# A change to a kernel

A Trainium2 kernel in raw Bass. Each change is traced through the code before it is run; then its result is given, and at the end why.

## The inputs

From the reference program:

~~~python
kernel_name = 'mk_adaln_ffn_d1_seqx_r2_5ca7ce'
_drawn_inputs = setup_inputs
def setup_inputs(seed: int=0):
    np.random.seed(seed)
    _w = jnp.asarray
    def _rec_inputs():
        import jax
        import jax.numpy as jnp
        _rk = jax.random.key(seed)
        x = -7.109e-05 + 0.9999 * jax.random.normal(jax.random.fold_in(_rk, 1), (32, 128, 2048), jnp.float32)
        _lenS = 128 - jax.random.randint(jax.random.fold_in(_rk, 7), (32,), 0, max(1, 128 // 4) + 1, jnp.int32)
        _lenS2 = 128 - jax.random.randint(jax.random.fold_in(_rk, 8), (32,), 0, max(1, 128 // 4) + 1, jnp.int32)
        itok_B_0_30 = jax.random.randint(jax.random.fold_in(_rk, 11), (32,), 0, 31, jnp.int32)
        return (x, itok_B_0_30)
    x, itok_B_0_30 = _rec_inputs()
    def _L0_cond_setup():
        import jax, jax.numpy as jnp
        import numpy as np
        B, C, D, T, S = (64, 128, 128, 2048, 32)
        key = jax.random.key(seed)
        k1, k2, k3 = jax.random.split(key, 3)
        x = jax.random.normal(k1, (B, C, T), dtype=jnp.float32)
        subjects = jax.random.randint(k2, (B,), 0, S, dtype=jnp.int64)
        weights = jax.random.normal(k3, (S, C, D), dtype=jnp.float32) * (1.0 / np.sqrt(C))
        return {'x': x, 'subjects': subjects, 'weights': weights}
    _L0_cond_all = _L0_cond_setup()
    _L0_cond_in = {k: v for k, v in _L0_cond_all.items() if k in ('weights',)}
    del _L0_cond_all
    def _L0_ffn_setup():
        import jax, jax.numpy as jnp
        import numpy as np
        BATCH, TOK, DIM, OUT = (4, 1024, 2048, 2048)
        E, R, TOP_K = (8, 16, 2)
        SCALING = 16.0 / R
        key = jax.random.key(seed)
        ks = jax.random.split(key, 6)
        return {'x': jax.random.normal(ks[0], (BATCH, TOK, DIM), dtype=jnp.float32), 'W_base': jax.random.normal(ks[1], (OUT, DIM), dtype=jnp.float32) / np.sqrt(DIM), 'b_base': jax.random.normal(ks[2], (OUT,), dtype=jnp.float32) * 0.01, 'W_gate': jax.random.normal(ks[3], (E, DIM), dtype=jnp.float32) * 0.01, 'A': jax.random.normal(ks[4], (E, R, DIM), dtype=jnp.float32) / np.sqrt(DIM), 'B': jax.random.normal(ks[5], (OUT, OUT // OUT * R * 0 + R), dtype=jnp.float32)[None].repeat(E, 0) * 0.0 + jax.random.normal(ks[5], (E, OUT, R), dtype=jnp.float32) * 0.02}
    _L0_ffn_all = _L0_ffn_setup()
    _L0_ffn_in = {k: v for k, v in _L0_ffn_all.items() if k in ('W_base', 'b_base', 'W_gate', 'A', 'B')}
    del _L0_ffn_all
    return {'x': x, 'itok_B_0_30': itok_B_0_30, 'L0_cond_weights': _L0_cond_in['weights'], 'L0_ffn_W_base': _L0_ffn_in['W_base'], 'L0_ffn_b_base': _L0_ffn_in['b_base'], 'L0_ffn_W_gate': _L0_ffn_in['W_gate'], 'L0_ffn_A': _L0_ffn_in['A'], 'L0_ffn_B': _L0_ffn_in['B']}
def setup_inputs(seed=0):
    import zlib
    import numpy as np
    out = dict(_drawn_inputs(seed))
    spreads = {}
    factors = {'L0_ffn_b_base': 8.0}
    for name, (base, spread) in spreads.items():
        noise = np.random.default_rng([zlib.crc32(name.encode()), seed]).standard_normal(out[name].shape)
        drawn = base * np.exp(spread * noise) if base else spread * noise
        out[name] = jnp.asarray(drawn.astype(out[name].dtype))
    for name, factor in factors.items():
        out[name] = (out[name] * factor).astype(out[name].dtype)
    return out
~~~

## The kernel

This version passes the check below. Parts that the changes do not touch are left out, as marked.

~~~python
from contextlib import ExitStack
import concourse.bass as bass
from concourse import mybir
P = 128
NB = 32
T = 2048
O = 2048
KC = T // P
OC = 512
NOC = O // OC
E, R = 8, 16
ER = E * R
HW = ER + E
GK = OC // P
NG = KC // GK
NW = O // P
SCALING = 16.0 / R
TOP = 2.0 ** 14
EXP_MASK = 0x7F800000
TINY = 2.0 ** -60
Y_DOWN = 2.0 ** -22
Y_UNIT = 2.0 ** -6
ALU = mybir.AluOpType
ACT = mybir.ActivationFunctionType
# ... lines 25 to 29 left out
AX_X = mybir.AxisListType.X
RMAX = bass.bass_isa.ReduceOp.max
GROUP_A = NG
GROUP_B = 2 * NG
GROUP_W = 3 * NG
SPLIT_W = 2 * NG
FILL_A, FILL_G, FILL_GT, FILL_W, FILL_B = range(5)
ROWS_A, ROWS_G, ROWS_W, ROWS_B = range(4)
def group_y(b):
    return b * NG + (GROUP_W + NG * NW - NG)
def split_y(b):
    return b * NG + (SPLIT_W + NG * NW - NG)
def adaln_ffn_kernel(nc, x, idx, w_cond, w_base, b_base, w_gate, a_lora, b_lora, out):
    with ExitStack() as ctx:
        def sb(name, shape, dt=F32):
            return ctx.enter_context(nc.sbuf_tensor(name, shape, dt))
        def bank(name):
            return ctx.enter_context(nc.psum_tensor(name, [P, OC], F32))
        def sem(name):
            return ctx.enter_context(nc.semaphore(name))
        WT = sb("WT", [P, 2, KC, O], F16)
        AT = sb("AT", [P, 2, KC, HW], F16)
        BT = sb("BT", [P, 2, O], F16)
        inv_w = sb("inv_w", [P, O], BF16)
# ... lines 54 to 56 left out
        X = [sb("x_even", [P, T]), sb("x_odd", [P, T])]
        XP = sb("x_parts", [P, 2, T], F16)
        Y = sb("y_parts", [P, 2, KC, P], F16)
        WC = sb("w_cond", [P, P])
        WCP = sb("w_cond_parts", [P, 2, P], F16)
# ... lines 62 to 73 left out
        amax_all = sb("amax_all", [P, 2])
        clamped = sb("clamped", [P, 2])
        pow2 = sb("pow2", [P, 2])
        rpow2 = sb("rpow2", [P, 2])
        xw_scale = sb("xw_scale", [P, 2])
        y_inv = sb("y_inv", [P, 2])
        row_max = sb("row_max", [P, 1])
        row_clamped = sb("row_clamped", [P, 1])
        row_pow2 = sb("row_pow2", [P, 1])
        row_rpow2 = sb("row_rpow2", [P, 1])
        b_scale = sb("b_scale", [P, 1])
        neg_max = sb("neg_max", [P, 1])
        shifted = sb("shifted", [P, E])
# ... lines 87 to 89 left out
        first = sb("first", [P, 1])
# ... lines 91 to 107 left out
        tr = [bank("tr0"), bank("tr1")]
        ring = tr + [acc[1], delta[1]]
        h_ps = bank("h_ps")
        small = bank("small")
        xp_f32 = XP[:, :, :].rearrange("p s t -> p (s t)").bitcast(F32)
        stage = [X[1][:, :], bias[:, :], spare[:, :], xp_f32]
        STAGE_A, STAGE_G, STAGE_B, STAGE_BJ = range(4)
        STAGE_BT = STAGE_B
        idx_in = sem("idx_in")
        x_in = [sem("x_even_in"), sem("x_odd_in")]
        w_in = sem("w_in")
        stage_in = [sem(f"stage{i}_in") for i in range(4)]
        bias_in = sem("bias_in")
        out_done = [sem("out_even_done"), sem("out_odd_done")]
        consts = sem("consts")
        pool_chain = sem("pool_chain")
        amax_ready = sem("amax_ready")
        amax_shared = sem("amax_shared")
        xw_scale_ready = sem("xw_scale_ready")
        xw_hi = sem("xw_hi")
        xw_parts = sem("xw_parts")
        bias_added = sem("bias_added")
        rows_scale = sem("rows_scale")
        tr_filled = sem("tr_filled")
        tr_hi = sem("tr_hi")
        tr_emptied = sem("tr_emptied")
        small_filled = sem("small_filled")
        small_hi = sem("small_hi")
        small_emptied = sem("small_emptied")
        b_reordered = sem("b_reordered")
        bt_copied = sem("bt_copied")
# ... lines 139 to 151 left out
        rows_w = w_base.rearrange("(n p) t -> n p t", p=P)
        a_rows = a_lora.rearrange("e r t -> (e r) t")
        b_rows = b_lora.rearrange("e (p j) r -> p e (j r)", p=P)
        bias_row = b_base.rearrange("(a o) -> a o", a=1).to_broadcast([P, O])
        NJ = O // P
        b_staged = stage[STAGE_B].rearrange("p (e j r) -> p e j r", e=E, j=NJ)
        b_columns = stage[STAGE_BJ].rearrange("p (j e r) -> p e j r", e=E, j=NJ)
        def chunks(banks, j):
            return banks[j % len(banks)][:, :].rearrange("p (k n) -> p k n", k=GK)
        block = ctx.enter_context(nc.Block())
        @block.sync
        def _(sp):
            def load_xw(b, par):
                sp.dma_start(X[par][:, :], x[bass.ds(b, 1)].rearrange("a p t -> p (a t)")).then_inc(x_in[par], 16)
                row = sp.value_load(idx_sb[0:1, bass.ds(b, 1)], min_val=0, max_val=w_cond.shape[0] - 1)
                if not (isinstance(b, int) and b == 0):
                    sp.wait_ge(xw_parts, b)
                sp.dma_start(WC[:, :], w_cond[bass.ds(row, 1)].rearrange("a c d -> c (a d)")).then_inc(w_in, 16)
            def store(b, par):
                for oc in range(NOC):
                    sp.wait_ge(finished, b * NOC + (oc + 1))
                    sp.dma_start(out[bass.ds(b, 1), :, oc * OC:(oc + 1) * OC].rearrange("a p t -> p (a t)"),
                                 X[par][:, oc * OC:(oc + 1) * OC]).then_inc(out_done[par], 16)
            sp.dma_start(idx_sb[:, :], idx.rearrange("(a b) -> a b", a=1)).then_inc(idx_in, 16)
            sp.wait_ge(idx_in, 16)
            load_xw(0, 0)
            sp.dma_start(stage[STAGE_A], a_rows).then_inc(stage_in[STAGE_A], 16)
            sp.dma_start(stage[STAGE_G][0:E, :], w_gate).then_inc(stage_in[STAGE_G], 16)
            sp.dma_start(stage[STAGE_B].rearrange("p (e n) -> p e n", e=E), b_rows).then_inc(stage_in[STAGE_B], 16)
            for r in range(4):
                if r == 0:
                    sp.wait_ge(tr_filled, GROUP_A + NG)
                elif r == 1:
                    sp.wait_ge(small_filled, FILL_GT + 1)
                elif r == 2:
                    sp.wait_ge(bt_parts, 1)
                else:
                    sp.wait_ge(tr_filled, GROUP_B + NG)
                sp.dma_start(stage[r], rows_w[r]).then_inc(stage_in[r], 16)
            with sp.Fori(1, NW // 4) as q:
                for s in range(4):
                    sp.wait_ge(tr_filled, q * (4 * NG) + (GROUP_W + NG * (s - 3)))
                    sp.dma_start(stage[s], rows_w[bass.ds(q * 4 + s, 1)].rearrange("a p t -> p (a t)")
                                 ).then_inc(stage_in[s], 16)
            sp.wait_ge(tr_filled, GROUP_W + NG * (NW - 3))
            load_xw(1, 1)
            sp.wait_ge(tr_filled, GROUP_W + NG * (NW - 2))
            sp.dma_start(bias[:, :], bias_row).then_inc(bias_in, 16)
            sp.wait_ge(bias_added, 1)
            store(0, 0)
            sp.wait_ge(out_done[0], 16 * NOC)
            load_xw(2, 0)
            with sp.Fori(0, (NB - 4) // 2) as i:
                for b, par, n in ((i * 2 + 1, 1, i), (i * 2 + 2, 0, i + 1)):
                    store(b, par)
                    sp.wait_ge(out_done[par], (n + 1) * (16 * NOC))
                    load_xw(b + 2, par)
            store(NB - 3, 1)
            sp.wait_ge(out_done[1], 16 * NOC * (NB // 2 - 1))
            load_xw(NB - 1, 1)
            store(NB - 2, 0)
            store(NB - 1, 1)
            for par in range(2):
                sp.wait_ge(out_done[par], 16 * NOC * NB // 2)
        @block.gpsimd
        def _(pool):
            nc.gpsimd.memset(ident[:, :], 0.0).then_inc(pool_chain, 1)
            pool.wait_ge(pool_chain, 1)
            nc.gpsimd.affine_select(out=ident[:, :], in_=ident[:, :], compare_op=ALU.not_equal, fill=1.0, base=0,
                                    pattern=[[-1, P]], channel_multiplier=1).then_inc(consts, 1)
            for e in range(E):
                nc.gpsimd.memset(iota_m8[:, e:e + 1], float(e - E)).then_inc(consts, 1)
            nc.gpsimd.memset(ones[:, :], 1.0).then_inc(consts, 1)
            def share_maxima(b):
                pool.wait_ge(amax_ready, b + 1)
                nc.gpsimd.tensor_tensor(wait_taker[:, :], amax[:, :], ones[:, 0:2], ALU.mult)
                nc.gpsimd.partition_all_reduce(amax_all[:, :], amax[:, :], P, RMAX).then_inc(amax_shared, 1)
            def add_bias(par):
                nc.gpsimd.tensor_tensor(X[par][:, :], X[par][:, :], bias[:, :], ALU.add).then_inc(bias_added, 1)
            pool.wait_ge(consts, E + 2)
            share_maxima(0)
            pool.wait_ge(stage_in[STAGE_B], 16)
            pool.wait_ge(tr_filled, NG)
            nc.gpsimd.tensor_copy(b_columns, b_staged).then_inc(b_reordered, 1)
            share_maxima(1)
            pool.wait_ge(bias_in, 16)
            pool.wait_ge(finished, NOC)
            add_bias(0)
            pool.wait_ge(xw_parts, 2)
            add_bias(1)
            with pool.Fori(0, (NB - 2) // 2) as i:
                for b, par in ((i * 2 + 2, 0), (i * 2 + 3, 1)):
                    share_maxima(b)
                    pool.wait_ge(xw_parts, b + 1)
                    add_bias(par)
        @block.scalar
        def _(act):
            def split_x_hi(b, par):
                act.wait_ge(xw_scale_ready, b + 1)
                nc.scalar.activation(XP[:, 0, :], X[par][:, :], ACT.Copy, scale=xw_scale[:, 0:1])
                nc.scalar.activation(WCP[:, 0, :], WC[:, :], ACT.Copy, scale=xw_scale[:, 1:2]).then_inc(xw_hi, 1)
            def split_y_hi(group, banks, j):
                act.wait_ge(tr_filled, group + j + 1)
                nc.scalar.activation(Y[:, 0, GK * j:GK * (j + 1), :], chunks(banks, j),
                                     ACT.Copy, scale=Y_DOWN).then_inc(tr_hi, 1)
            def copy_scales(fill, dst):
                act.wait_ge(small_filled, fill + 1)
                nc.scalar.copy(dst, small[:, 0:dst.shape[1]]).then_inc(small_emptied, 1)
            def split_w_hi(r, group):
                for j in range(NG):
                    act.wait_ge(tr_filled, group + j + 1)
                    nc.scalar.activation(WT[:, 0, GK * j:GK * (j + 1), bass.ds(r * P, P)],
                                         chunks(ring, j), ACT.Copy).then_inc(tr_hi, 1)
            def exp_row(b):
                act.wait_ge(shifted_ready, b + 1)
                nc.scalar.activation(exps[:, :], shifted[:, :], ACT.Exp, accum_out=exp_sum[:, :]).then_inc(exps_ready, 1)
            def split_hwT_hi(b):
                act.wait_ge(hwT_filled, b + 1)
                nc.scalar.activation(hwT[:, 0, :], small[:, 0:P], ACT.Copy).then_inc(hwT_hi, 1)
            split_x_hi(0, 0)
            for j in range(NG):
                split_y_hi(0, ring, j)
            copy_scales(FILL_A, inv_ag[:, 0:ER])
            for j in range(NG):
                act.wait_ge(tr_filled, GROUP_A + j + 1)
                nc.scalar.activation(AT[:, 0, GK * j:GK * (j + 1), 0:ER], chunks(ring, j), ACT.Copy).then_inc(tr_hi, 1)
            copy_scales(FILL_G, inv_ag[:, ER:HW])
            act.wait_ge(small_filled, FILL_GT + 1)
            nc.scalar.activation(AT[:, 0, :, ER:HW], small[:, 0:KC * E].rearrange("p (k e) -> p k e", k=KC),
                                 ACT.Copy).then_inc(small_hi, 1)
            bt_cols = stage[STAGE_BT].rearrange("q (p j) -> q j p", j=NJ)
            for j in range(NG):
                act.wait_ge(tr_filled, GROUP_B + j + 1)
                nc.scalar.copy(bt_cols[:, GK * j:GK * (j + 1), :], chunks(ring, j)).then_inc(bt_copied, 1)
            copy_scales(FILL_W, inv_w[:, 0:P])
            split_w_hi(0, GROUP_W)
            act.wait_ge(rows_scale, ROWS_B + 1)
            nc.scalar.activation(BT[:, 0, :], stage[STAGE_BT], ACT.Copy, scale=b_scale[:, 0:1]).then_inc(bt_hi, 1)
            copy_scales(FILL_B, inv_b[:, :])
            exp_row(0)
            for r in range(1, 4):
                if r == 2:
                    split_hwT_hi(0)
                copy_scales(FILL_W + 1 + r, inv_w[:, r * P:(r + 1) * P])
                split_w_hi(r, GROUP_W + NG * r)
            with act.Fori(1, NW // 4) as q:
                for s in range(4):
                    r = q * 4 + s
                    copy_scales(r + (FILL_W + 1), inv_w[:, bass.ds(r * P, P)])
                    split_w_hi(r, r * NG + GROUP_W)
            split_x_hi(1, 1)
            for j in range(NG):
                split_y_hi(group_y(1), tr, j)
            def period(b, par):
                exp_row(b)
                split_hwT_hi(b)
                split_x_hi(b + 1, 1 - par)
                for j in range(NG):
                    split_y_hi(group_y(b + 1), tr, j)
# ... lines 311 to 316 left out
        def _(dve):
            chain = {"base": 0, "n": 0}
            def link(ins):
                chain["n"] += 1
                ins.then_inc(dve_chain, 1)
                dve.wait_ge(dve_chain, chain["base"] + chain["n"])
            def power_of_two(dst, src, clamped):
                link(nc.vector.tensor_scalar(clamped, src, TINY, None, ALU.max))
                link(nc.vector.tensor_scalar(dst.bitcast(U32), clamped.bitcast(U32), EXP_MASK, None, ALU.bitwise_and))
            def find_x_maxima(b, par, n):
                dve.wait_ge(x_in[par], 16 * (n + 1))
                nc.vector.tensor_reduce(amax[:, 0:1], X[par][:, :], AX_X, ALU.max, apply_absolute_value=True)
                dve.wait_ge(w_in, 16 * (b + 1))
                nc.vector.tensor_reduce(amax[:, 1:2], WC[:, :], AX_X, ALU.max,
                                        apply_absolute_value=True).then_inc(amax_ready, 1)
            def scale_x(b, par):
                dve.wait_ge(amax_shared, b + 1)
                power_of_two(pow2[:, :], amax_all[:, :], clamped[:, :])
                link(nc.vector.reciprocal(rpow2[:, :], pow2[:, :]))
                nc.vector.tensor_scalar(xw_scale[:, :], rpow2[:, :], TOP, None, ALU.mult).then_inc(xw_scale_ready, 1)
                link(nc.vector.scalar_tensor_tensor(out=y_inv[:, par:par + 1], in0=pow2[:, 0:1], scalar=Y_UNIT,
                                                    in1=pow2[:, 1:2], op0=ALU.mult, op1=ALU.mult))
            def split_x_lo(b, par):
                dve.wait_ge(xw_hi, b + 1)
                nc.vector.scalar_tensor_tensor(out=XP[:, 1, :], in0=X[par][:, :], scalar=xw_scale[:, 0:1],
                                               in1=XP[:, 0, :], op0=ALU.mult, op1=ALU.subtract)
                nc.vector.scalar_tensor_tensor(out=WCP[:, 1, :], in0=WC[:, :], scalar=xw_scale[:, 1:2],
                                               in1=WCP[:, 0, :], op0=ALU.mult, op1=ALU.subtract).then_inc(xw_parts, 1)
            def split_lo(hi, dst, dst_hi, src, down=1.0):
                dve.wait_ge(tr_hi, hi + 1)
                nc.vector.scalar_tensor_tensor(out=dst, in0=src, scalar=down, in1=dst_hi,
                                               op0=ALU.mult, op1=ALU.subtract).then_inc(tr_emptied, 1)
            def split_y_lo(hi, banks, j):
                ks = slice(GK * j, GK * (j + 1))
                split_lo(hi + j, Y[:, 1, ks, :], Y[:, 0, ks, :], chunks(banks, j), Y_DOWN)
            def split_w_lo(r, hi):
                for j in range(NG):
                    ks = slice(GK * j, GK * (j + 1))
                    split_lo(hi + j, WT[:, 1, ks, bass.ds(r * P, P)], WT[:, 0, ks, bass.ds(r * P, P)], chunks(ring, j))
            def scale_of_rows(rows, parity, before, scale_dst=None):
                p = rows.shape[0]
                link(nc.vector.tensor_reduce(row_max[0:p, :], rows, AX_X, ALU.max, apply_absolute_value=True))
                power_of_two(row_pow2[0:p, :], row_max[0:p, :], row_clamped[0:p, :])
                link(nc.vector.reciprocal(row_rpow2[0:p, :], row_pow2[0:p, :]))
                for used, count in before:
                    dve.wait_ge(used, count)
                if scale_dst is None:
                    nc.vector.tensor_scalar(diag[0:p, parity, 0, :], ident[0:p, :], row_rpow2[0:p, :], TOP,
                                            ALU.mult, ALU.mult)
                else:
                    nc.vector.tensor_scalar(scale_dst, row_rpow2[0:p, :], TOP, None, ALU.mult)
                nc.vector.tensor_scalar(diag[0:p, parity, 1, :], ident[0:p, :], row_pow2[0:p, :], 1.0 / TOP,
                                        ALU.mult, ALU.mult).then_inc(rows_scale, 1)
            def routing(b, par):
                dve.wait_ge(h_ready, b + 1)
                link(nc.vector.scalar_tensor_tensor(out=h[:, :], in0=h_ps[:, 0:HW], scalar=y_inv[:, par:par + 1],
                                                    in1=inv_ag[:, :], op0=ALU.mult, op1=ALU.mult))
                link(nc.vector.tensor_reduce(neg_max[:, :], h[:, ER:HW], AX_X, ALU.max, negate=True))
                nc.vector.tensor_scalar(shifted[:, :], h[:, ER:HW], neg_max[:, :], None,
                                        ALU.add).then_inc(shifted_ready, 1)
                dve.wait_ge(shifted_ready, b + 1)
                link(nc.vector.scalar_tensor_tensor(out=found[:, :], in0=shifted[:, :], scalar=0.0, in1=iota_m8[:, :],
                                                    op0=ALU.is_equal, op1=ALU.mult))
                link(nc.vector.tensor_reduce(first[:, :], found[:, :], AX_X, ALU.min))
                link(nc.vector.tensor_scalar(pick1[:, :], iota_m8[:, :], first[:, :], None, ALU.is_equal))
                link(nc.vector.scalar_tensor_tensor(out=rest[:, :], in0=pick1[:, :], scalar=-1e38, in1=shifted[:, :],
                                                    op0=ALU.mult, op1=ALU.add))
                link(nc.vector.tensor_reduce(rest_max[:, :], rest[:, :], AX_X, ALU.max))
                link(nc.vector.scalar_tensor_tensor(out=found[:, :], in0=rest[:, :], scalar=rest_max[:, :],
                                                    in1=iota_m8[:, :], op0=ALU.is_equal, op1=ALU.mult))
                link(nc.vector.tensor_reduce(first[:, :], found[:, :], AX_X, ALU.min))
                link(nc.vector.tensor_scalar(pick2[:, :], iota_m8[:, :], first[:, :], None, ALU.is_equal))
                link(nc.vector.tensor_tensor(picked[:, :], pick1[:, :], pick2[:, :], ALU.add))
                dve.wait_ge(exps_ready, b + 1)
                link(nc.vector.reciprocal(rtop[:, :], exp_sum[:, :]))
                link(nc.vector.scalar_tensor_tensor(out=top_p[:, :], in0=exps[:, :], scalar=rtop[:, :],
                                                    in1=picked[:, :], op0=ALU.mult, op1=ALU.mult))
                link(nc.vector.tensor_reduce(top_sum[:, :], top_p[:, :], AX_X, ALU.add))
                link(nc.vector.reciprocal(rtop[:, :], top_sum[:, :]))
                link(nc.vector.tensor_scalar(route[:, :], top_p[:, :], rtop[:, :], SCALING, ALU.mult, ALU.mult))
                link(nc.vector.tensor_tensor(hw[:, :, :], h[:, 0:ER].rearrange("p (e r) -> p e r", e=E),
                                             route[:, :].rearrange("p (e a) -> p e a", a=1).to_broadcast([P, E, R]),
                                             ALU.mult))
                hw_flat = hw[:, :, :].rearrange("p e r -> p (e r)")
                link(nc.vector.tensor_tensor(hw_flat, hw_flat, inv_b[:, :], ALU.mult))
                link(nc.vector.tensor_reduce(hw_max[:, :], hw_flat, AX_X, ALU.max, apply_absolute_value=True))
                power_of_two(hw_pow2[:, :], hw_max[:, :], hw_clamped[:, :])
                link(nc.vector.reciprocal(hw_rpow2[:, :], hw_pow2[:, :]))
                nc.vector.tensor_scalar(hw_inv[:, :], hw_pow2[:, :], 1.0 / TOP, None, ALU.mult)
                nc.vector.tensor_scalar(hw_flat, hw_flat, hw_rpow2[:, :], TOP, ALU.mult, ALU.mult).then_inc(hw_ready, 1)
            def split_hwT_lo(b):
                dve.wait_ge(hwT_hi, b + 1)
                nc.vector.scalar_tensor_tensor(out=hwT[:, 1, :], in0=small[:, 0:P], scalar=1.0, in1=hwT[:, 0, :],
                                               op0=ALU.mult, op1=ALU.subtract).then_inc(hwT_ready, 1)
            def finish(b, par, oc, half):
                cols = bass.ds(oc * OC, OC)
                if not (isinstance(b, int) and b == 0):
                    dve.wait_ge(finished, b * NOC + oc)
                dve.wait_ge(acc_done, b * NOC + oc + 1)
                nc.vector.scalar_tensor_tensor(out=scaled_acc[:, :], in0=acc[half][:, :], scalar=y_inv[:, par:par + 1],
                                               in1=inv_w[:, cols], op0=ALU.mult, op1=ALU.mult)
                nc.vector.scalar_tensor_tensor(out=X[par][:, cols], in0=delta[half][:, :], scalar=hw_inv[:, :],
                                               in1=X[par][:, cols], op0=ALU.mult, op1=ALU.add).then_inc(acc_read, 1)
                dve.wait_ge(acc_read, b * NOC + oc + 1)
                nc.vector.tensor_tensor(X[par][:, cols], X[par][:, cols], scaled_acc[:, :], ALU.add).then_inc(finished, 1)
            find_x_maxima(0, 0, 0)
            dve.wait_ge(consts, E + 2)
            dve.wait_ge(stage_in[STAGE_A], 16)
            scale_of_rows(stage[STAGE_A], 0, [])
            scale_x(0, 0)
            split_x_lo(0, 0)
            dve.wait_ge(stage_in[STAGE_G], 16)
            scale_of_rows(stage[STAGE_G][0:E, :], 1, [])
            for j in range(NG):
                split_y_lo(0, ring, j)
            for j in range(NG):
                ks = slice(GK * j, GK * (j + 1))
                split_lo(NG + j, AT[:, 1, ks, 0:ER], AT[:, 0, ks, 0:ER], chunks(ring, j))
            dve.wait_ge(small_hi, 1)
            nc.vector.scalar_tensor_tensor(out=AT[:, 1, :, ER:HW],
                                           in0=small[:, 0:KC * E].rearrange("p (k e) -> p k e", k=KC), scalar=1.0,
                                           in1=AT[:, 0, :, ER:HW], op0=ALU.mult,
                                           op1=ALU.subtract).then_inc(small_emptied, 1)
            dve.wait_ge(stage_in[0], 32)
            scale_of_rows(stage[0], 0, [(tr_filled, GROUP_A + NG)])
            dve.wait_ge(bt_copied, NG)
            scale_of_rows(stage[STAGE_BT], 1, [(small_filled, FILL_GT + 1)], b_scale[:, :])
            split_w_lo(0, SPLIT_W)
            dve.wait_ge(stage_in[1], 32)
            scale_of_rows(stage[1], 0, [(tr_filled, GROUP_W + NG)])
            dve.wait_ge(bt_hi, 1)
            nc.vector.scalar_tensor_tensor(out=BT[:, 1, :], in0=stage[STAGE_BT], scalar=b_scale[:, :],
                                           in1=BT[:, 0, :], op0=ALU.mult, op1=ALU.subtract).then_inc(bt_parts, 1)
            dve.wait_ge(small_emptied, FILL_B + 1)
            routing(0, 0)
            split_w_lo(1, SPLIT_W + NG)
            dve.wait_ge(stage_in[2], 32)
            scale_of_rows(stage[2], 1, [(small_filled, FILL_B + 1)])
            split_hwT_lo(0)
            dve.wait_ge(stage_in[3], 16)
            scale_of_rows(stage[3], 0, [(tr_filled, GROUP_W + NG * 2)])
            split_w_lo(2, SPLIT_W + NG * 2)
            def w_blocks(q):
                for s in range(4):
                    r = q * 4 + s
                    dve.wait_ge(stage_in[s], (q + (2 if s < 3 else 1)) * 16)
                    scale_of_rows(stage[s], (s + 1) % 2, [(tr_filled, r * NG + (GROUP_W - NG))])
                    split_w_lo(r - 1, r * NG + (SPLIT_W - NG))
                dve.wait_ge(small_emptied, q * 4 + (FILL_W + 1))
                finish(0, 0, q - 1, 0)
            start, per_block = chain["n"], 4
            with dve.Fori(1, NW // 4) as q:
                chain["base"], chain["n"] = q * (4 * per_block) + (start - 4 * per_block), 0
                w_blocks(q)
                assert chain["n"] == 4 * per_block
            chain["base"], chain["n"] = start + (NW - 4) * per_block, 0
            split_w_lo(NW - 1, SPLIT_W + NG * (NW - 1))
            dve.wait_ge(small_emptied, FILL_W + 1 + NW)
            find_x_maxima(1, 1, 0)
            scale_x(1, 1)
            split_x_lo(1, 1)
            for j in range(NG):
                split_y_lo(split_y(1), tr, j)
            finish(0, 0, NOC - 1, 1)
            def period(b, par, n):
                routing(b, par)
                split_hwT_lo(b)
                find_x_maxima(b + 1, 1 - par, n)
                scale_x(b + 1, 1 - par)
                split_x_lo(b + 1, 1 - par)
                dve.wait_ge(bias_added, b + 1)
                for oc in range(NOC - 1):
                    finish(b, par, oc, oc % 2)
                for j in range(NG):
                    split_y_lo(split_y(b + 1), tr, j)
                finish(b, par, NOC - 1, (NOC - 1) % 2)
# ... lines 493 to 505 left out
        def _(pe):
            def three(dst, lhs, rhs, start, stop):
                nc.tensor.matmul(dst, lhs[0], rhs[0], start=start, stop=False)
                nc.tensor.matmul(dst, lhs[0], rhs[1], start=False, stop=False)
                return nc.tensor.matmul(dst, lhs[1], rhs[0], start=False, stop=stop)
            def cond_group(emptied, banks, j):
                if emptied is not None:
                    pe.wait_ge(tr_emptied, emptied)
                for c in range(GK):
                    ks = slice((GK * j + c) * P, (GK * j + c + 1) * P)
                    mm = three(banks[j % len(banks)][:, c * P:(c + 1) * P], [XP[:, s, ks] for s in range(2)],
                               [WCP[:, s, :] for s in range(2)], True, True)
                mm.then_inc(tr_filled, 1)
            def lora_features(b, splits):
                for j in range(NG):
                    pe.wait_ge(tr_emptied, splits + (j + 1))
                    for k in range(GK * j, GK * (j + 1)):
                        mm = three(h_ps[:, 0:HW], [Y[:, s, k, :] for s in range(2)], [AT[:, s, k, :] for s in range(2)],
                                   k == 0, k == KC - 1)
                mm.then_inc(h_ready, 1)
            def base_step(oc, half, k):
                cols = bass.ds(oc * OC, OC)
                three(acc[half][:, :], [Y[:, s, k, :] for s in range(2)], [WT[:, s, k, cols] for s in range(2)],
                      k == 0, k == KC - 1)
            def delta_step(oc, half):
                cols = bass.ds(oc * OC, OC)
                three(delta[half][:, :], [hwT[:, s, :] for s in range(2)], [BT[:, s, cols] for s in range(2)],
                      True, True).then_inc(acc_done, 1)
            def transpose_hw(b):
                pe.wait_ge(hw_ready, b + 1)
                nc.tensor.transpose(small[:, 0:P], hw[:, :, :].rearrange("p e r -> p (e r)"),
                                    ident[:, :]).then_inc(hwT_filled, 1)
            def spread_scales(parity, ready, emptied, p=P):
                pe.wait_ge(rows_scale, ready)
                if emptied is not None:
                    pe.wait_ge(small_emptied, emptied)
                nc.tensor.matmul(small[:, 0:p], ones[0:p, :], diag[0:p, parity, 1, 0:p],
                                 start=True, stop=True).then_inc(small_filled, 1)
            def transpose_group(rows, parity, used, j):
                pe.wait_ge(*used)
                for c in range(GK):
                    dst = ring[j][:, c * P:(c + 1) * P]
                    chunk = rows[:, (GK * j + c) * P:(GK * j + c + 1) * P]
                    if parity is None:
                        mm = nc.tensor.transpose(dst, chunk, ident[:, :])
                    else:
                        mm = nc.tensor.matmul(dst, chunk, diag[:, parity, 0, :], start=True, stop=True)
                mm.then_inc(tr_filled, 1)
            pe.wait_ge(xw_parts, 1)
            for j in range(NG):
# ... lines 556 to 560 left out
            spread_scales(1, ROWS_G + 1, FILL_A + 1, E)
            pe.wait_ge(small_emptied, FILL_G + 1)
            for k in range(KC):
                mm = nc.tensor.matmul(small[:, k * E:(k + 1) * E], stage[STAGE_G][0:E, k * P:(k + 1) * P],
                                      diag[0:E, 1, 0, 0:E], start=True, stop=True)
            mm.then_inc(small_filled, 1)
            pe.wait_ge(b_reordered, 1)
            for j in range(NG):
                transpose_group(stage[STAGE_BJ], None, (tr_emptied, NG + j + 1), j)
            spread_scales(0, ROWS_W + 1, FILL_GT + 1)
            for j in range(NG):
                transpose_group(stage[0], 0, (bt_copied, j + 1), j)
            lora_features(0, 0)
            spread_scales(1, ROWS_B + 1, FILL_W + 1)
            for r in range(1, 4):
                if r == 2:
                    pe.wait_ge(small_emptied, FILL_W + 2 + 1)
                    transpose_hw(0)
                    pe.wait_ge(hwT_ready, 1)
                spread_scales((r + 1) % 2, ROWS_B + r + 1, FILL_W + 1 + r)
                for j in range(NG):
                    transpose_group(stage[r], (r + 1) % 2, (tr_emptied, SPLIT_W + NG * (r - 1) + j + 1), j)
            beside = {(s, j): [] for s in range(4) for j in range(NG)}
            for k, slot in zip(range(KC), [(0, 1), (0, 1), (0, 2), (0, 2), (0, 3), (0, 3), (1, 0), (1, 0), (1, 1),
                                           (1, 2), (1, 3), (2, 0), (2, 0), (2, 1), (2, 2), (2, 3)]):
                beside[slot].append(k)
            with pe.Fori(1, NW // 4) as q:
                for s in range(4):
                    spread_scales((s + 1) % 2, q * 4 + (ROWS_B + s + 1), q * 4 + (FILL_W + 1 + s))
                    for j in range(NG):
                        transpose_group(stage[s], (s + 1) % 2,
                                        (tr_emptied, q * (4 * NG) + (SPLIT_W + NG * (s - 1) + j + 1)), j)
                        for k in beside[s, j]:
                            base_step(q - 1, 0, k)
                    if s == 2:
                        delta_step(q - 1, 0)
            pe.wait_ge(tr_emptied, SPLIT_W + NG * NW)
            pe.wait_ge(small_emptied, FILL_W + 1 + NW)
            for k in range(KC):
                base_step(NOC - 1, 1, k)
                if k in (9, 11, 13, 15):
                    if k == 9:
                        pe.wait_ge(xw_parts, 2)
                    cond_group(split_y(1) + (k - 9) // 2 - 1, tr, (k - 9) // 2)
            delta_step(NOC - 1, 1)
            def period(b, last=False):
                lora_features(b, split_y(b))
                for oc in range(NOC):
                    pe.wait_ge(acc_read, b * NOC + (oc - 1))
                    for k in range(KC):
                        base_step(oc, oc % 2, k)
# ... lines 612 to 625 left out
_INS = ['x', 'itok_B_0_30', 'L0_cond_weights', 'L0_ffn_W_base', 'L0_ffn_b_base', 'L0_ffn_W_gate', 'L0_ffn_A',
        'L0_ffn_B']
_OUTS = [((NB, P, O), 'float32')]
def kernel(**inputs):
# ... lines 630 to 635 left out
    for name in _INS:
        a = _np.ascontiguousarray(inputs[name])
        arrays[f"in_{name}_dram"] = a
        args.append(nc.dram_tensor(f"in_{name}_dram", a.shape, _mybir.dt.from_np(a.dtype), kind="ExternalInput").ap())
    for i, (shape, dtype) in enumerate(_OUTS):
        dt = _mybir.dt.from_np(_np.dtype(dtype))
        args.append(nc.dram_tensor(f"out_{i}_dram", shape, dt, kind="ExternalOutput").ap())
# ... lines 643 to 647 left out
~~~

## The check

Each version is built for the chip and then run in the instruction-level simulator with its race detector on. The run must end, and the outputs must be finite and agree with the reference within bounds. A version can fail by a data race, a semaphore race, a deadlock, NaN or inf, wrong values, a read of memory that it has not written, or a refusal by the build. The simulator fills memory that was never written with NaN and refuses most reads of bytes that still belong to an earlier tile.

## Change 1, to the kernel above

~~~diff
--- before.py
+++ after.py
@@ -77,7 +77,7 @@
         rpow2 = sb("rpow2", [P, 2])
         xw_scale = sb("xw_scale", [P, 2])
         y_inv = sb("y_inv", [P, 2])
-        row_max = sb("row_max", [P, 1])
+        row_sum = sb("row_sum", [P, 2])
         row_clamped = sb("row_clamped", [P, 1])
         row_pow2 = sb("row_pow2", [P, 1])
         row_rpow2 = sb("row_rpow2", [P, 1])
@@ -111,8 +111,10 @@
         small = bank("small")
         xp_f32 = XP[:, :, :].rearrange("p s t -> p (s t)").bitcast(F32)
         stage = [X[1][:, :], bias[:, :], spare[:, :], xp_f32]
-        STAGE_A, STAGE_G, STAGE_B, STAGE_BJ = range(4)
+        STAGE_A, STAGE_G, STAGE_B = range(3)
         STAGE_BT = STAGE_B
+        b_by_column = WT[:, 1, KC - 2:KC, :].rearrange("p k o -> p (k o)").bitcast(F32)
+        discard = BT[:, 0, :]
         idx_in = sem("idx_in")
         x_in = [sem("x_even_in"), sem("x_odd_in")]
         w_in = sem("w_in")
@@ -127,6 +129,7 @@
         xw_hi = sem("xw_hi")
         xw_parts = sem("xw_parts")
         bias_added = sem("bias_added")
+        rows_summed = sem("rows_summed")
         rows_scale = sem("rows_scale")
         tr_filled = sem("tr_filled")
         tr_hi = sem("tr_hi")
@@ -155,14 +158,18 @@
         bias_row = b_base.rearrange("(a o) -> a o", a=1).to_broadcast([P, O])
         NJ = O // P
         b_staged = stage[STAGE_B].rearrange("p (e j r) -> p e j r", e=E, j=NJ)
-        b_columns = stage[STAGE_BJ].rearrange("p (j e r) -> p e j r", e=E, j=NJ)
+        b_columns = b_by_column.rearrange("p (j e r) -> p e j r", e=E, j=NJ)
         def chunks(banks, j):
             return banks[j % len(banks)][:, :].rearrange("p (k n) -> p k n", k=GK)
         block = ctx.enter_context(nc.Block())
         @block.sync
         def _(sp):
             def load_xw(b, par):
+                load_x(b, par)
+                load_w(b)
+            def load_x(b, par):
                 sp.dma_start(X[par][:, :], x[bass.ds(b, 1)].rearrange("a p t -> p (a t)")).then_inc(x_in[par], 16)
+            def load_w(b):
                 row = sp.value_load(idx_sb[0:1, bass.ds(b, 1)], min_val=0, max_val=w_cond.shape[0] - 1)
                 if not (isinstance(b, int) and b == 0):
                     sp.wait_ge(xw_parts, b)
@@ -173,9 +180,10 @@
                     sp.dma_start(out[bass.ds(b, 1), :, oc * OC:(oc + 1) * OC].rearrange("a p t -> p (a t)"),
                                  X[par][:, oc * OC:(oc + 1) * OC]).then_inc(out_done[par], 16)
             sp.dma_start(idx_sb[:, :], idx.rearrange("(a b) -> a b", a=1)).then_inc(idx_in, 16)
+            load_x(0, 0)
+            sp.dma_start(stage[STAGE_A], a_rows).then_inc(stage_in[STAGE_A], 16)
             sp.wait_ge(idx_in, 16)
-            load_xw(0, 0)
-            sp.dma_start(stage[STAGE_A], a_rows).then_inc(stage_in[STAGE_A], 16)
+            load_w(0)
             sp.dma_start(stage[STAGE_G][0:E, :], w_gate).then_inc(stage_in[STAGE_G], 16)
             sp.dma_start(stage[STAGE_B].rearrange("p (e n) -> p e n", e=E), b_rows).then_inc(stage_in[STAGE_B], 16)
             for r in range(4):
@@ -186,7 +194,7 @@
                 elif r == 2:
                     sp.wait_ge(bt_parts, 1)
                 else:
-                    sp.wait_ge(tr_filled, GROUP_B + NG)
+                    sp.wait_ge(tr_filled, NG)
                 sp.dma_start(stage[r], rows_w[r]).then_inc(stage_in[r], 16)
             with sp.Fori(1, NW // 4) as q:
                 for s in range(4):
@@ -230,9 +238,6 @@
                 nc.gpsimd.tensor_tensor(X[par][:, :], X[par][:, :], bias[:, :], ALU.add).then_inc(bias_added, 1)
             pool.wait_ge(consts, E + 2)
             share_maxima(0)
-            pool.wait_ge(stage_in[STAGE_B], 16)
-            pool.wait_ge(tr_filled, NG)
-            nc.gpsimd.tensor_copy(b_columns, b_staged).then_inc(b_reordered, 1)
             share_maxima(1)
             pool.wait_ge(bias_in, 16)
             pool.wait_ge(finished, NOC)
@@ -254,6 +259,12 @@
                 act.wait_ge(tr_filled, group + j + 1)
                 nc.scalar.activation(Y[:, 0, GK * j:GK * (j + 1), :], chunks(banks, j),
                                      ACT.Copy, scale=Y_DOWN).then_inc(tr_hi, 1)
+            def sum_rows(n, rows, junk):
+                p = rows.shape[0]
+                nc.scalar.activation(junk, rows, ACT.Abs, accum_out=row_sum[0:p, n % 2:n % 2 + 1]).then_inc(rows_summed, 1)
+            def sum_w_rows(r, s, loads, part):
+                act.wait_ge(stage_in[s], loads)
+                sum_rows(s + 1, stage[s].rearrange("p (k n) -> p k n", k=KC), WT[:, part, :, bass.ds(r * P, P)])
             def copy_scales(fill, dst):
                 act.wait_ge(small_filled, fill + 1)
                 nc.scalar.copy(dst, small[:, 0:dst.shape[1]]).then_inc(small_emptied, 1)
@@ -268,7 +279,13 @@
             def split_hwT_hi(b):
                 act.wait_ge(hwT_filled, b + 1)
                 nc.scalar.activation(hwT[:, 0, :], small[:, 0:P], ACT.Copy).then_inc(hwT_hi, 1)
+            act.wait_ge(stage_in[STAGE_A], 16)
+            sum_rows(ROWS_A, stage[STAGE_A], discard)
+            act.wait_ge(stage_in[STAGE_G], 16)
+            sum_rows(ROWS_G, stage[STAGE_G][0:E, :], discard[0:E, :])
             split_x_hi(0, 0)
+            act.wait_ge(stage_in[STAGE_B], 16)
+            nc.scalar.copy(b_columns, b_staged).then_inc(b_reordered, 1)
             for j in range(NG):
                 split_y_hi(0, ring, j)
             copy_scales(FILL_A, inv_ag[:, 0:ER])
@@ -279,26 +296,35 @@
             act.wait_ge(small_filled, FILL_GT + 1)
             nc.scalar.activation(AT[:, 0, :, ER:HW], small[:, 0:KC * E].rearrange("p (k e) -> p k e", k=KC),
                                  ACT.Copy).then_inc(small_hi, 1)
+            sum_w_rows(0, 0, 32, 0)
             bt_cols = stage[STAGE_BT].rearrange("q (p j) -> q j p", j=NJ)
             for j in range(NG):
                 act.wait_ge(tr_filled, GROUP_B + j + 1)
                 nc.scalar.copy(bt_cols[:, GK * j:GK * (j + 1), :], chunks(ring, j)).then_inc(bt_copied, 1)
+            act.wait_ge(bt_copied, NG)
+            sum_rows(ROWS_B, stage[STAGE_BT], discard)
             copy_scales(FILL_W, inv_w[:, 0:P])
             split_w_hi(0, GROUP_W)
+            sum_w_rows(1, 1, 32, 0)
             act.wait_ge(rows_scale, ROWS_B + 1)
             nc.scalar.activation(BT[:, 0, :], stage[STAGE_BT], ACT.Copy, scale=b_scale[:, 0:1]).then_inc(bt_hi, 1)
             copy_scales(FILL_B, inv_b[:, :])
             exp_row(0)
-            for r in range(1, 4):
-                if r == 2:
-                    split_hwT_hi(0)
-                copy_scales(FILL_W + 1 + r, inv_w[:, r * P:(r + 1) * P])
-                split_w_hi(r, GROUP_W + NG * r)
+            copy_scales(FILL_W + 1 + 1, inv_w[:, P:2 * P])
+            sum_w_rows(2, 2, 32, 0)
+            split_w_hi(1, GROUP_W + NG)
+            split_hwT_hi(0)
+            copy_scales(FILL_W + 1 + 2, inv_w[:, 2 * P:3 * P])
+            sum_w_rows(3, 3, 16, 0)
+            split_w_hi(2, GROUP_W + NG * 2)
             with act.Fori(1, NW // 4) as q:
                 for s in range(4):
                     r = q * 4 + s
-                    copy_scales(r + (FILL_W + 1), inv_w[:, bass.ds(r * P, P)])
-                    split_w_hi(r, r * NG + GROUP_W)
+                    sum_w_rows(r, s, (q + (2 if s < 3 else 1)) * 16, 1)
+                    copy_scales(r + FILL_W, inv_w[:, bass.ds((r - 1) * P, P)])
+                    split_w_hi(r - 1, r * NG + (GROUP_W - NG))
+            copy_scales(FILL_W + NW, inv_w[:, O - P:O])
+            split_w_hi(NW - 1, GROUP_W + NG * (NW - 1))
             split_x_hi(1, 1)
             for j in range(NG):
                 split_y_hi(group_y(1), tr, j)
@@ -349,14 +375,12 @@
             def split_y_lo(hi, banks, j):
                 ks = slice(GK * j, GK * (j + 1))
                 split_lo(hi + j, Y[:, 1, ks, :], Y[:, 0, ks, :], chunks(banks, j), Y_DOWN)
-            def split_w_lo(r, hi):
-                for j in range(NG):
+            def split_w_lo(r, hi, j):
                     ks = slice(GK * j, GK * (j + 1))
                     split_lo(hi + j, WT[:, 1, ks, bass.ds(r * P, P)], WT[:, 0, ks, bass.ds(r * P, P)], chunks(ring, j))
-            def scale_of_rows(rows, parity, before, scale_dst=None):
-                p = rows.shape[0]
-                link(nc.vector.tensor_reduce(row_max[0:p, :], rows, AX_X, ALU.max, apply_absolute_value=True))
-                power_of_two(row_pow2[0:p, :], row_max[0:p, :], row_clamped[0:p, :])
+            def scale_of_rows(n, parity, before, p=P, scale_dst=None):
+                dve.wait_ge(rows_summed, n + 1)
+                power_of_two(row_pow2[0:p, :], row_sum[0:p, parity:parity + 1], row_clamped[0:p, :])
                 link(nc.vector.reciprocal(row_rpow2[0:p, :], row_pow2[0:p, :]))
                 for used, count in before:
                     dve.wait_ge(used, count)
@@ -421,12 +445,10 @@
                 nc.vector.tensor_tensor(X[par][:, cols], X[par][:, cols], scaled_acc[:, :], ALU.add).then_inc(finished, 1)
             find_x_maxima(0, 0, 0)
             dve.wait_ge(consts, E + 2)
-            dve.wait_ge(stage_in[STAGE_A], 16)
-            scale_of_rows(stage[STAGE_A], 0, [])
             scale_x(0, 0)
+            scale_of_rows(ROWS_A, 0, [])
             split_x_lo(0, 0)
-            dve.wait_ge(stage_in[STAGE_G], 16)
-            scale_of_rows(stage[STAGE_G][0:E, :], 1, [])
+            scale_of_rows(ROWS_G, 1, [], E)
             for j in range(NG):
                 split_y_lo(0, ring, j)
             for j in range(NG):
@@ -437,41 +459,43 @@
                                            in0=small[:, 0:KC * E].rearrange("p (k e) -> p k e", k=KC), scalar=1.0,
                                            in1=AT[:, 0, :, ER:HW], op0=ALU.mult,
                                            op1=ALU.subtract).then_inc(small_emptied, 1)
-            dve.wait_ge(stage_in[0], 32)
-            scale_of_rows(stage[0], 0, [(tr_filled, GROUP_A + NG)])
-            dve.wait_ge(bt_copied, NG)
-            scale_of_rows(stage[STAGE_BT], 1, [(small_filled, FILL_GT + 1)], b_scale[:, :])
-            split_w_lo(0, SPLIT_W)
-            dve.wait_ge(stage_in[1], 32)
-            scale_of_rows(stage[1], 0, [(tr_filled, GROUP_W + NG)])
+            scale_of_rows(ROWS_W, 0, [(tr_filled, GROUP_A + NG)])
+            scale_of_rows(ROWS_B, 1, [(small_filled, FILL_GT + 1)], scale_dst=b_scale[:, :])
+            for j in range(NG):
+                split_w_lo(0, SPLIT_W, j)
+            scale_of_rows(ROWS_B + 1, 0, [(tr_filled, GROUP_W + NG)])
             dve.wait_ge(bt_hi, 1)
             nc.vector.scalar_tensor_tensor(out=BT[:, 1, :], in0=stage[STAGE_BT], scalar=b_scale[:, :],
                                            in1=BT[:, 0, :], op0=ALU.mult, op1=ALU.subtract).then_inc(bt_parts, 1)
             dve.wait_ge(small_emptied, FILL_B + 1)
             routing(0, 0)
-            split_w_lo(1, SPLIT_W + NG)
-            dve.wait_ge(stage_in[2], 32)
-            scale_of_rows(stage[2], 1, [(small_filled, FILL_B + 1)])
+            for j in range(NG):
+                split_w_lo(1, SPLIT_W + NG, j)
+            scale_of_rows(ROWS_B + 2, 1, [(small_filled, FILL_B + 1)])
             split_hwT_lo(0)
-            dve.wait_ge(stage_in[3], 16)
-            scale_of_rows(stage[3], 0, [(tr_filled, GROUP_W + NG * 2)])
-            split_w_lo(2, SPLIT_W + NG * 2)
-            def w_blocks(q):
+            scale_of_rows(ROWS_B + 3, 0, [(tr_filled, GROUP_W + NG * 2)])
+            for j in range(NG):
+                split_w_lo(2, SPLIT_W + NG * 2, j)
+            def w_blocks(q, first=False):
                 for s in range(4):
                     r = q * 4 + s
-                    dve.wait_ge(stage_in[s], (q + (2 if s < 3 else 1)) * 16)
-                    scale_of_rows(stage[s], (s + 1) % 2, [(tr_filled, r * NG + (GROUP_W - NG))])
-                    split_w_lo(r - 1, r * NG + (SPLIT_W - NG))
-                dve.wait_ge(small_emptied, q * 4 + (FILL_W + 1))
-                finish(0, 0, q - 1, 0)
-            start, per_block = chain["n"], 4
-            with dve.Fori(1, NW // 4) as q:
-                chain["base"], chain["n"] = q * (4 * per_block) + (start - 4 * per_block), 0
+                    scale_of_rows(r + ROWS_B, (s + 1) % 2, [(tr_filled, r * NG + (GROUP_W - NG))])
+                    for j in range(NG):
+                        split_w_lo(r - 1, r * NG + (SPLIT_W - NG), j)
+                        if s == 0 and j == 0 and not first:
+                            dve.wait_ge(small_emptied, q * 4 + (FILL_W + 1 - 4))
+                            finish(0, 0, q - 2, 0)
+            w_blocks(1, first=True)
+            start, per_block = chain["n"], 3
+            with dve.Fori(2, NW // 4) as q:
+                chain["base"], chain["n"] = q * (4 * per_block) + (start - 8 * per_block), 0
                 w_blocks(q)
-                assert chain["n"] == 4 * per_block
-            chain["base"], chain["n"] = start + (NW - 4) * per_block, 0
-            split_w_lo(NW - 1, SPLIT_W + NG * (NW - 1))
+                assert chain["n"] == 4 * per_block, chain["n"]
+            chain["base"], chain["n"] = start + (NW - 8) * per_block, 0
+            for j in range(NG):
+                split_w_lo(NW - 1, SPLIT_W + NG * (NW - 1), j)
             dve.wait_ge(small_emptied, FILL_W + 1 + NW)
+            finish(0, 0, NOC - 2, 0)
             find_x_maxima(1, 1, 0)
             scale_x(1, 1)
             split_x_lo(1, 1)
@@ -566,7 +590,7 @@
             mm.then_inc(small_filled, 1)
             pe.wait_ge(b_reordered, 1)
             for j in range(NG):
-                transpose_group(stage[STAGE_BJ], None, (tr_emptied, NG + j + 1), j)
+                transpose_group(b_by_column, None, (tr_emptied, NG + j + 1), j)
             spread_scales(0, ROWS_W + 1, FILL_GT + 1)
             for j in range(NG):
                 transpose_group(stage[0], 0, (bt_copied, j + 1), j)
@@ -581,8 +605,7 @@
                 for j in range(NG):
                     transpose_group(stage[r], (r + 1) % 2, (tr_emptied, SPLIT_W + NG * (r - 1) + j + 1), j)
             beside = {(s, j): [] for s in range(4) for j in range(NG)}
-            for k, slot in zip(range(KC), [(0, 1), (0, 1), (0, 2), (0, 2), (0, 3), (0, 3), (1, 0), (1, 0), (1, 1),
-                                           (1, 2), (1, 3), (2, 0), (2, 0), (2, 1), (2, 2), (2, 3)]):
+            for k, slot in zip(range(KC), [(0, 1)] + [(s, j) for s in range(4) for j in range(NG)][1:]):
                 beside[slot].append(k)
             with pe.Fori(1, NW // 4) as q:
                 for s in range(4):
@@ -592,8 +615,7 @@
                                         (tr_emptied, q * (4 * NG) + (SPLIT_W + NG * (s - 1) + j + 1)), j)
                         for k in beside[s, j]:
                             base_step(q - 1, 0, k)
-                    if s == 2:
-                        delta_step(q - 1, 0)
+                delta_step(q - 1, 0)
             pe.wait_ge(tr_emptied, SPLIT_W + NG * NW)
             pe.wait_ge(small_emptied, FILL_W + 1 + NW)
             for k in range(KC):
~~~

### Trace

1. Hunks in order.
- `row_max` [P,1] becomes `row_sum` [P,2].
- `b_by_column` is a float32 view of `WT[:, 1, 14:16, :]`; `discard` is `BT[:, 0, :]`; there is a new semaphore `rows_summed`.
- SP: `load_xw` is split in two, the first loads are reordered, and the W3 load waits `tr_filled >= NG`.
- Pool: the B reorder and its waits leave.
- ACT: Abs with `accum_out` per row block, the B reorder, and W splits lagging the sums by one block.
- DVE: `scale_of_rows` reads `row_sum`; W block 4-7 is peeled; `finish` moves one trip later; `per_block` is 3.
- PE: B transposes read `b_by_column`; the `beside` slots and `delta_step` move.

2. Scratch for B. `WT[:, 1, 14:16, :]` is 2*2048 fp16 = 8192 bytes = 2048 float32, contiguous. The writer is `nc.scalar.copy(b_columns, b_staged).then_inc(b_reordered, 1)` after `stage_in[STAGE_B] >= 16`; the reader PE waits `b_reordered >= 1`. Could anything overwrite it first? `sum_w_rows(0, 0, 32, 0)` and the other blocks below 4 put junk in part 0. The first part 1 write is DVE `split_w_lo(0)`, gated by `tr_hi` above 8, hence by W0 transposes that PE issues after the B transposes. Part 1 junk starts at r=4. The scratch survives its use.

3. Junk elsewhere. Blocks A, G and B write `BT[:, 0, :]`, long before the true `BT` hi write, which waits `rows_scale >= 4`. A then G write partitions 0-7 of it with no completion wait between. Both are ACT writes; the Trainium skill's PSUM page states that the ScalarE queue is strict FIFO, and the hazard pages warn of reads after writes. Nobody reads the junk. How the detector treats this write pair is not stated, so a small doubt stays. Before B's sum, `act.wait_ge(bt_copied, NG)` covers the same-engine read after write of `stage[2]`.

4. Counts of `rows_summed`: A 1, G 2, W0 3, B 4, W1 5, W2 6, W3 7, Wr r+4. DVE waits n+1: ROWS_W 3, ROWS_B 4, `ROWS_B + 1` 5, `r + ROWS_B` r+4. All agree, including r=4 (8) and r=15 (19).

5. Which column of `row_sum` does each reader take? A is column 0/0, G 1/1, B 1/1, W1 0/0, W2 1/1, W3 0/0, loop (s+1)%2 on both sides. W0 differs: ACT calls `sum_rows(s + 1, ...)` with s=0, column 1, while DVE calls `scale_of_rows(ROWS_W, 0, ...)`, column 0. Column 0 still holds A's sums, all 128 rows written, so W0 is scaled by A's row sums.

6. Does that give wrong values? `diag` slot 0 gets TOP/pow2 and slot 1 gets pow2/TOP from the same `row_pow2`, so the scale cancels through `inv_w`. `A` and `W_base` are both normals over sqrt(2048); a row sum is near 36, pow2 is 32, and scaled weights are about 11 with maxima near 60. fp16 holds them, and hi plus lo keeps about 22 bits. The slip costs nothing in value. It is also race-free: column 0 is next written by W1's sum, which follows `split_w_hi(0)`, itself after W0's `rows_scale`.

7. Do sums in place of maxima lose range? Sum bounds max, so scaled values stay under 2^15. Gate weights come out near 10, B about 10 to 20. Low parts near 2^-8 are normal fp16 with subnormal steps far below. Row sums are well above TINY. Precision holds.

8. `row_sum` overwrites: the Wr sum writes the column of r-2. ACT has then done `split_w_hi(r-2)`, whose `tr_filled` implies PE's wait on that `rows_scale`. W2 over B: ACT waited `rows_scale >= 4`. W0 over G: ACT waited `small_filled >= 3`, after G's scale. Ordered.

9. Stage buffers. DVE's `stage_in` waits left; ACT holds them: 32, 32, 32, 16, then q=1 48, 48, 48, 32. PE reads a stage only after `rows_scale`, which follows ACT's sum. Reload of stage 0 at q=1 waits tr_filled 16, W0 done; at q=3, s=3 it waits 60 = 12+4*12, W11 done. Stage 3 aliases `XP`; its last reader is the condition matmuls, finished at tr_filled 4. No early load.

10. Startup progress. ACT needs A and G, which SP issues unconditionally. PE finishes A at tr_filled 8, SP loads W0, ACT sums it (3), then copies B columns after PE's B transposes; PE needs only `b_reordered` and tr_emptied there. W2's load needs `bt_parts`, which DVE gives before routing. ACT's W2 sum precedes split 1, and DVE needs split 1 only after routing, whose `exp_row(0)` precedes this on ACT. PE's `transpose_hw(0)` needs small_emptied 6: A, G, GT, W0, B, W1, given by the copy placed before the W2 sum. W3's sum follows W2's copy, which follows `hwT_ready`; DVE has passed `split_hwT_lo(0)`. No cycle.

11. ACT loop. q=1, s=0: sum W4, `copy_scales(7)` waits 8 (W3's fill), split 3 at tr_filled above 24 = 12+12. Middle, q=2, s=1 (r=9): copy index 11, W8. After the loop index 19 is W15. `small_emptied` ends at 20, matching the DVE wait FILL_W+1+16.

12. `finish` one trip later. q=2: wait small_emptied 8, W3's inv_w copied (count FILL_W+2+3); acc_done 1 comes from PE's trip q=1. Is `acc[0]` overwritten before being read? PE's first base matmul in trip q comes after the j=1 transpose group, which waits for lo(4q-1, j=1), and DVE issues that after `finish`. `finish` waits its own `acc_read`. At q=2 the PE wait is 32+8-4+2=38, one above the count reached before `finish`. The read is first. DVE's scale of 4q and lo(4q-1, 0) depend on PE work before that trip's `delta_step` or earlier, so acc_done arrives.

13. Base slots: 16 entries, k=0,1 at (0,1), k=2 at (0,2), k=3 at (0,3), k=4 at (1,0). k=0..3 need lo group 0 of block 4q-1, already waited; k=4 needs group 1, waited at (0,1). k=15 is at (3,3), then `delta_step`. The last finish, NOC-2, waits acc_done 3 and makes acc_read 3, which period(1) needs at oc=0.

14. Chain: 3 links per block, 12 per trip. Base at q=2 is start+24-24=start; after two trips it is start+24=(16-8)*3. Exact. `scaled_acc` reuse is separated by links.

15. Operands: Abs from SBUF to fp16 SBUF with an fp32 accumulator; abs is in the exp set per the Trainium skill's ScalarE page. The three-dimensional row view matches the junk shape, and a narrower accumulation would still cancel as in step 6. The 4-D copy fits the pattern. Space grows by a few bytes.

16. Weighing: the column slip is harmless; the remaining doubts are the A/G junk write pair and builder checks on `accum_out`. The riskiest new access, the delayed read of `acc[0]`, is closed by PE's tr_emptied wait at j=1. The forecast is a pass.

Verdict before the run: it passes the check (chance of passing: 86 in 100).

### Result

The version failed with a data race.

~~~text
RaceCondition: Single-core race (core 0)
WRITE(BT) without proper synchronization with prior op WRITE(BT) which is Activation instruction #1, but this WRITE is only synchronized with Activation instructions through #0.
Prior Instruction I-412 : ACT Activation wait:S[stage0_in]>=16 out=[dt.float16@BT_set:[[4096, 128], [1, 2048]], dt.float32@row_sum_set:[[2, 128], [1, 1]]] in=[dt.float32@x_odd_set:[[2048, 128], [1, 2048]], 0, 1, 0] func=ActivationFunctionType.Abs  update:S[rows_summed]++1
Current Instruction I-414 : ACT Activation wait:S[stage1_in]>=16 out=[dt.float16@BT_set:[[4096, 8], [1, 2048]], dt.float32@row_sum_set+1:[[2, 8], [1, 1]]] in=[dt.float32@bias_set:[[2048, 8], [1, 2048]], 0, 1, 0] func=ActivationFunctionType.Abs  update:S[rows_summed]++1
~~~

## Why change 1 failed

Another version passed the same check. Against the failing version:

~~~diff
--- before.py
+++ after.py
@@ -282,7 +282,7 @@
             act.wait_ge(stage_in[STAGE_A], 16)
             sum_rows(ROWS_A, stage[STAGE_A], discard)
             act.wait_ge(stage_in[STAGE_G], 16)
-            sum_rows(ROWS_G, stage[STAGE_G][0:E, :], discard[0:E, :])
+            sum_rows(ROWS_G, stage[STAGE_G][0:E, :], BT[0:E, 1, :])
             split_x_hi(0, 0)
             act.wait_ge(stage_in[STAGE_B], 16)
             nc.scalar.copy(b_columns, b_staged).then_inc(b_reordered, 1)
@@ -302,6 +302,7 @@
                 act.wait_ge(tr_filled, GROUP_B + j + 1)
                 nc.scalar.copy(bt_cols[:, GK * j:GK * (j + 1), :], chunks(ring, j)).then_inc(bt_copied, 1)
             act.wait_ge(bt_copied, NG)
+            act.wait_ge(rows_summed, ROWS_W + 1)
             sum_rows(ROWS_B, stage[STAGE_BT], discard)
             copy_scales(FILL_W, inv_w[:, 0:P])
             split_w_hi(0, GROUP_W)
~~~

`sum_rows(ROWS_A, stage[STAGE_A], discard)` and `sum_rows(ROWS_G, stage[STAGE_G][0:E, :], discard[0:E, :])` both write junk to `BT[:, 0, :]`, overlapping on partitions 0 to 7. Between them stands only `act.wait_ge(stage_in[STAGE_G], 16)`, which a DMA raises. Each sum increments `rows_summed`, but ACT never waits on it, so at I-414 ACT is synchronized only through #0 while I-412 is #1. The message supplies the rule for this pair: these two overlapping writes on ACT need a wait or an explicit drain that shows the earlier one complete.

The first hunk of the repair sends G's junk to `BT[0:E, 1, :]`, so the two regions are disjoint. That cures this pair.

The second hunk adds `act.wait_ge(rows_summed, ROWS_W + 1)`. A's junk is already ordered before B's through DVE, PE and `tr_filled`. The wait names W0's sum, which like B's sum writes column 1 of `row_sum`; the copies behind `bt_copied` come after W0's sum on ACT, so the wait on `bt_copied` already covers it.

For the reported pair only the checker objects: no code reads the junk, and the real `BT` high half is written after `rows_scale` reaches 4, which follows both sums. Either landing order leaves the output unchanged.

The trace in hindsight. Step 3 found the exact pair and set it aside: "Both are ACT writes; the Trainium skill's PSUM page states that the ScalarE queue is strict FIFO". It assumed queue order could stand for completion. The printed kernel orders same-engine hazards by semaphore, as in `link(...)` and in `dve.wait_ge(finished, b * NOC + oc)` before `scaled_acc` is rewritten. The two `sum_rows` calls had no such wait.

Step 8 tested W2 over B and W0 over G in `row_sum`, but skipped B over W0. `sum_w_rows(0, 0, 32, 0)` uses column 1 through `s + 1`, and `sum_rows(ROWS_B, ...)` uses column 1 too; the wait on `bt_copied` covers the former. Step 5 had found that column. This is not a second unordered pair; the passing version adds the wait on `rows_summed` between the two. The column mismatch of step 5 itself remains in the passing version, as step 6 allowed. Step 11 gave the copy index at r=9 as 11; `copy_scales(r + FILL_W, ...)` gives 12, which is W8's fill, so the slip did not affect the verdict. Step 16 ranked the junk pair as a small doubt, though it occurs on every schedule.

To carry over. When a change adds instructions whose outputs are thrown away into a shared buffer, list every same-engine pair of overlapping writes outside PE, accumulator columns included, and require a wait or an explicit drain that implies the earlier write completed. Under this checker neither queue order nor an unread result excuses such a pair outside PE.
